# A change to a kernel

A Trainium2 kernel in Tile. Each change is traced through the code before it is run; then its result is given, and at the end why.

## The inputs

From the reference program:

~~~python
kernel_name = 'mk_adaln_ffn_d1_seqx_r4_50c2d7'
_drawn_inputs = setup_inputs
def setup_inputs(seed: int=0):
    np.random.seed(seed)
    _w = jnp.asarray
    def _rec_inputs():
        import jax
        import jax.numpy as jnp
        _rk = jax.random.key(seed)
        x = -1.394e-06 + 0.9999 * jax.random.normal(jax.random.fold_in(_rk, 1), (16, 256, 512), jnp.float32)
        _lenS = 256 - jax.random.randint(jax.random.fold_in(_rk, 7), (16,), 0, max(1, 256 // 4) + 1, jnp.int32)
        _lenS2 = 256 - jax.random.randint(jax.random.fold_in(_rk, 8), (16,), 0, max(1, 256 // 4) + 1, jnp.int32)
        cond_2048 = -0.00499425 + 1.0058 * jax.random.normal(jax.random.fold_in(_rk, 11), (16, 512), jnp.float32)
        return (x, cond_2048)
    x, cond_2048 = _rec_inputs()
    def _L0_cond_setup():
        import jax, jax.numpy as jnp
        import numpy as np
        B, T, D = (16, 128, 512)
        key = jax.random.key(seed)
        k0, k1, k2, k3 = jax.random.split(key, 4)
        scale = 1.0 / np.sqrt(D)
        return {'initial_state': jax.random.normal(k0, (B, D), jnp.float32), 'inputs': jax.random.normal(k1, (B, T, D), jnp.float32), 'W_ih': jax.random.normal(k2, (D, 3 * D), jnp.float32) * scale, 'W_hh': jax.random.normal(k3, (D, 3 * D), jnp.float32) * scale, 'b_ih': jnp.zeros((3 * D,), jnp.float32), 'b_hh': jnp.zeros((3 * D,), jnp.float32)}
    _L0_cond_all = _L0_cond_setup()
    _L0_cond_in = {k: v for k, v in _L0_cond_all.items() if k in ('W_ih', 'W_hh', 'b_ih', 'b_hh')}
    del _L0_cond_all
    def _L0_ffn_setup():
        import jax, jax.numpy as jnp
        import numpy as np
        NUM_EXPERTS = 16
        C = 1.0
        key = jax.random.key(seed)
        k1, k2, k3 = jax.random.split(key, 3)
        b, s, h = (4, 512, 512)
        return {'x': jax.random.normal(k1, (b, s, h), dtype=jnp.float32), 'router_w': jax.random.normal(k2, (h, NUM_EXPERTS), dtype=jnp.float32) * 0.02, 'router_b': jnp.zeros((NUM_EXPERTS,), dtype=jnp.float32), 'expert_w': jax.random.normal(k3, (h, h), dtype=jnp.float32) * 0.02, 'expert_b': jnp.zeros((h,), dtype=jnp.float32)}
    _L0_ffn_all = _L0_ffn_setup()
    _L0_ffn_in = {k: v for k, v in _L0_ffn_all.items() if k in ('router_w', 'router_b', 'expert_w', 'expert_b')}
    del _L0_ffn_all
    return {'x': x, 'cond_2048': cond_2048, 'L0_cond_W_ih': _L0_cond_in['W_ih'], 'L0_cond_W_hh': _L0_cond_in['W_hh'], 'L0_cond_b_ih': _L0_cond_in['b_ih'], 'L0_cond_b_hh': _L0_cond_in['b_hh'], 'L0_ffn_router_w': _L0_ffn_in['router_w'], 'L0_ffn_router_b': _L0_ffn_in['router_b'], 'L0_ffn_expert_w': _L0_ffn_in['expert_w'], 'L0_ffn_expert_b': _L0_ffn_in['expert_b']}
def setup_inputs(seed=0):
    import zlib
    import numpy as np
    out = dict(_drawn_inputs(seed))
    spreads = {'L0_cond_b_ih': (0.0, 0.8),
     'L0_cond_b_hh': (0.0, 0.8),
     'L0_ffn_router_b': (0.0, 0.8),
     'L0_ffn_expert_b': (0.0, 0.718)}
    factors = {'cond_2048': 8.0, 'L0_cond_W_hh': 4.561, 'L0_ffn_router_w': 3.627}
    for name, (base, spread) in spreads.items():
        noise = np.random.default_rng([zlib.crc32(name.encode()), seed]).standard_normal(out[name].shape)
        drawn = base * np.exp(spread * noise) if base else spread * noise
        out[name] = jnp.asarray(drawn.astype(out[name].dtype))
    for name, factor in factors.items():
        out[name] = (out[name] * factor).astype(out[name].dtype)
    return out
~~~

## The kernel

This version passes the check below.

~~~python
from contextlib import ExitStack
import concourse.bass as bass
import concourse.tile as tile
from concourse import mybir
from concourse.masks import make_identity
from concourse._compat import with_exitstack
F32 = mybir.dt.float32
BF16 = mybir.dt.bfloat16
F16 = mybir.dt.float16
I32 = mybir.dt.int32
AF = mybir.ActivationFunctionType
ALU = mybir.AluOpType
AX = mybir.AxisListType
@with_exitstack
def kernel_body(
    ctx: ExitStack,
    tc: tile.TileContext,
    x: bass.AP,
    cond: bass.AP,
    w_ih: bass.AP,
    w_hh: bass.AP,
    b_ih: bass.AP,
    b_hh: bass.AP,
    router_w: bass.AP,
    router_b: bass.AP,
    expert_w: bass.AP,
    expert_b: bass.AP,
    out: bass.AP,
):
    nc = tc.nc
    B, T, D = x.shape
    E = router_w.shape[1]
    P = 128
    QD = 32
    KC = D // P
    TG = P // B
    NG = T // TG
    TOPK = min(B * T // E, B * T)
    const = ctx.enter_context(tc.tile_pool(name="const", bufs=1))
    xs = const.tile([P, NG, D], F32, name="xs")
    ht = const.tile([P, NG, KC, P], F32, name="ht")
    HD = D // 2
    ewr = const.tile([P, KC, E + D], F32, name="ewr")
    lg = const.tile([P, E, NG], F32, name="lg")
    eb = const.tile([P, D], F32, name="eb")
    tot = const.tile([P, NG], F32, name="tot")
    QG = NG * E // P
    GH = P // E
    NQ = T // 4
    N_EARLY = 10
    ident = const.tile([P, P], F32, name="ident")
    same_f = const.tile([P, P], F32, name="same_f")
    same_h = const.tile([P, P], F16, name="same_h")
    row_of = const.tile([P, GH], F32, name="row_of")
    ones_b = const.tile([P, B], F32, name="ones_b")
    zero = xs[:, NG - 1, D - P // 2 :].bitcast(BF16)
    nc.gpsimd.memset(zero, 0.0)
    make_identity(nc, ident)
    def make_masks():
        nc.gpsimd.memset(ones_b, 1.0)
        shift = GH.bit_length() - 1
        at = xs[:, 10, 0:3].bitcast(I32)
        nc.gpsimd.iota(at[:, 0:1], pattern=[[0, 1]], base=0, channel_multiplier=1)
        nc.vector.tensor_single_scalar(at[:, 1:2], at[:, 0:1], shift, ALU.logical_shift_right)
        nc.vector.tensor_single_scalar(at[:, 2:3], at[:, 0:1], GH - 1, ALU.bitwise_and)
        at_f = xs[:, 11, 0:3]
        nc.vector.tensor_copy(at_f, at)
        to_i = xs[:, 11, P : 3 * P].bitcast(I32).rearrange("p (o e h) -> p o e h", o=2, h=GH)
        nc.gpsimd.iota(to_i[:, 0, :, :], pattern=[[1, E], [0, GH]], base=0, channel_multiplier=0)
        nc.gpsimd.iota(to_i[:, 1, :, :], pattern=[[0, E], [1, GH]], base=0, channel_multiplier=0)
        to = xs[:, 10, P : 3 * P].rearrange("p (o n) -> p o n", o=2)
        nc.vector.tensor_copy(to, to_i.rearrange("p o e h -> p o (e h)"))
        nc.vector.tensor_scalar(same_f, to[:, 0, :], at_f[:, 1:2], None, ALU.is_equal)
        nc.vector.tensor_copy(same_h, same_f)
        nc.vector.tensor_scalar(row_of, to[:, 1, 0:GH], at_f[:, 2:3], None, ALU.is_equal)
    def begin_sums(bank):
        n = bank.shape[-1]
        nc.tensor.matmul(
            bank, zero, zero[:, 0:E].unsqueeze(1).to_broadcast([P, n // E, E]), start=True, stop=True
        )
    early_groups = list(range(N_EARLY))
    late_groups = [g for g in range(NG) if g not in early_groups]
    AHEAD = 6
    RING = NG - 5
    def wide(g):
        return ht[:, g, :, :].rearrange("p k d -> p (k d)")
    ps_m = ctx.enter_context(tc.tile_pool(name="ps_m", bufs=2, space=bass.MemoryType.PSUM))
    def late_part(g, pe, k, cols):
        for j in range(KC):
            q = slice(QD * j, QD * (j + 1))
            nc.tensor.matmul(
                pe[q, cols],
                ht[:, g, k, q],
                ewr[:, k, E:][:, cols],
                start=False,
                stop=(k == KC - 1),
                tile_position=(0, QD * j),
                skip_group_check=True,
            )
    whole, halves_d = slice(0, D), [slice(0, HD), slice(HD, D)]
    quarters = [slice(P * i, P * (i + 1)) for i in range(KC)]
    late_items = [(g, whole) for g in late_groups[:-1]] + [(late_groups[-1], half) for half in halves_d]
    late = []
    late_sums = {}
    late_done = []
    gated = []
    def late_begin(pool):
        g, cols = late_items[len(late_done) + len(late)]
        pe = pool.tile([P, D], F32, name="pe", tag="pe")
        nc.scalar.copy(pe[:, cols], eb[:, cols])
        late.append(pe)
    def late_parts():
        for i, (g, cols) in enumerate(late_items):
            pe = late[0]
            for k in range(KC):
                for part in [cols] if gated or cols != whole else quarters:
                    late_part(g, pe, k, part)
                    if k == KC - 1 and part.stop == cols.stop:
                        if i + 2 < len(late_items):
                            late_begin(ps_m if (i + 2) % 6 < 2 else late_pool[0])
                        late.pop(0)
                        late_done.append((g, cols))
                        if gated:
                            late_sums[g, cols.start] = pe
                        else:
                            nc.scalar.copy(wide(g), pe)
                    yield
    late_pool = []
    parts = late_parts()
    def expert_for(n):
        for _ in range(n):
            next(parts, None)
    with (
        tc.tile_pool(name="wts", bufs=1) as wts,
        tc.tile_pool(name="xa", bufs=1) as xap,
        tc.tile_pool(name="xT", bufs=2) as xtp,
        tc.tile_pool(name="gates", bufs=1) as gp,
        tc.tile_pool(name="states", bufs=1) as sp,
        tc.tile_pool(name="ps_g", bufs=1, space=bass.MemoryType.PSUM) as ps_g,
    ):
        hs = sp.tile([P, KC, 2 * TG + 1, B], F32, name="hs")
        def slot(s):
            return 1 + (s - 1) % (2 * TG) if s else 0
        wih = wts.tile([P, KC, 3, D], F32, name="wih")
        whh = wts.tile([P, KC, 3, D], F32, name="whh")
        bias = wts.tile([P, 4, P], F32, name="bias")
        ring = xs[:, RING:, :].rearrange("p g d -> p (g d)")[:, 0 : AHEAD * 3 * P].rearrange(
            "p (s g d) -> p s g d", g=3, d=P
        )
        W2 = 3 * D // 2
        C2 = 3 * P // 2
        spare = xs[:, RING:, :].rearrange("p g d -> p (g d)")[:, AHEAD * 3 * P : AHEAD * 3 * P + C2]
        t_flat = xs[:, RING - 9 : RING, :].rearrange("p g d -> p (g d)").rearrange(
            "p (t k n) -> p t k n", t=3, n=W2
        )
        t1, t2, nt4 = (t_flat[:, i] for i in range(3))
        sums = xs[:, RING - 10, :].rearrange("p (i m n) -> p i m n", i=4, m=2)
        rb = wts.tile([P, E], F32, name="rb")
        b_raw = xs[0:2, 3:6, :]
        b_n = xs[0:1, 6, :]
        c0 = xs[0:B, 7, :]
        ones = wts.tile([2, QD], F32, name="ones")
        nc.vector.memset(ones, 1.0)
        r_bank, n_bank, z_bank, x_bank0, x_bank1, l_bank = banks = [
            ps_g.tile([P, D], F32, name=f"gates{i}") for i in range(6)
        ]
        rr, hn, zz = ([bank[:, P * i : P * (i + 1)] for i in range(2)] for bank in (r_bank, n_bank, z_bank))
        lgt = l_bank[:, 0:P]
        def quadrant(j, m=QD):
            return slice(QD * j, QD * j + m)
        def columns(ap, j):
            return ap.rearrange("p (c j i) -> p j c i", j=KC, i=QD)[:, j]
        xT = {}
        def load_xa(g, xa, j, qs):
            for o in range(2):
                q = QD * j + B * o
                qs[o].dma_start(
                    out=xa[q : q + B],
                    in_=x[:, g * TG + o : (g + 1) * TG : 2, j * P : (j + 1) * P],
                )
        def load_x(g, j, s):
            cols = slice(j * P, (j + 1) * P)
            nc.gpsimd.tensor_copy(xs[0:1, g, cols][:, 0:1], hs[0:1, 0, slot(s), 0:1])
            nc.sync.dma_start(out=xs[:, g, cols], in_=x[:, g * TG : (g + 1) * TG, cols])
        def new_xa():
            return xap.tile([P, TG // 2, P], F32, name="xa")
        def turn_x(g, xa, pairs=slice(0, TG // 2)):
            if g not in xT:
                xT[g] = xtp.tile([P, TG // 2, P], F32, name="xt")
            nc.vector.transpose(
                xT[g][:, pairs, :].rearrange("p q (c r) -> p q c r", c=KC),
                xa[:, pairs, :].rearrange("p q (i c) -> p q c i", c=KC),
            )
        queues = (nc.sync, nc.scalar)
        ET = mybir.EngineType
        dummy = gp.tile([1, 1], F32, name="dummy")
        with tc.manual_schedule(engines={ET.SP, ET.Activation, ET.Pool}):
            def load_gate(gate, queue):
                queue.dma_start(
                    out=whh[:, :, gate, :],
                    in_=w_hh[:, gate * D : (gate + 1) * D].rearrange("(c p) n -> p c n", c=KC),
                )
            def load_k(k, queue):
                queue.dma_start(
                    out=wih[:, k].rearrange("p g d -> p (g d)"),
                    in_=w_ih.rearrange("(p c) n -> p c n", c=KC)[:, k, :],
                )
            nc.gpsimd.dma_start(out=c0, in_=cond)
            nc.sync.dma_start(out=xs[:, 0, :], in_=x[:, 0:TG, :])
            load_k(0, nc.scalar)
            load_k(1, nc.sync)
            load_k(2, nc.scalar)
            load_k(3, nc.sync)
            load_gate(0, nc.scalar)
            load_gate(2, nc.sync)
            load_gate(1, nc.scalar)
            nc.sync.dma_start(out=xs[:, 1, :], in_=x[:, TG : 2 * TG, :])
            nc.scalar.activation(dummy, ones[0:1, 0:1], AF.Sigmoid)
            for dst, src in (
                (b_raw[0:1], b_ih.rearrange("(o g d) -> o g d", o=1, d=D)),
                (b_raw[1:2], b_hh.rearrange("(o g d) -> o g d", o=1, d=D)),
                (b_n, b_hh[2 * D :].rearrange("(o d) -> o d", o=1)),
            ):
                nc.gpsimd.dma_start(out=dst, in_=src)
            nc.sync.dma_start(out=ewr[:, :, E:], in_=expert_w.rearrange("(c p) n -> p c n", c=KC))
            nc.sync.dma_start(out=ewr[:, :, 0:E], in_=router_w.rearrange("(c p) n -> p c n", c=KC))
            nc.gpsimd.dma_start(out=rb, in_=router_b.rearrange("(o e) -> o e", o=1).to_broadcast([P, E]))
            nc.sync.dma_start(out=eb, in_=expert_b.rearrange("(o d) -> o d", o=1).to_broadcast([P, D]))
        def biases(bank):
            for i, rows in enumerate((b_raw[:, 0, :], b_raw[:, 1, :], b_raw[0:1, 2, :], b_n)):
                for j in range(KC):
                    nc.tensor.matmul(
                        bank[quadrant(j), P * i : P * (i + 1)],
                        ones[0 : rows.shape[0]],
                        columns(rows, j),
                        start=False,
                        stop=True,
                        tile_position=(0, QD * j),
                        skip_group_check=True,
                    )
        turned = gp.tile([P, P], F32, name="nT")
        def of_step(ap, odd):
            return ap.rearrange("p (c q b) -> p c q b", q=2, b=B)[:, :, odd, :]
        def gather(g, k):
            n = TG - 1 if g == NG - 1 else TG
            at = slot(g * TG + 1)
            nc.scalar.copy(
                ht[:, g, k, :].rearrange("p (b t) -> p b t", t=TG)[:, :, 0:n],
                hs[:, k, at : at + n, :].rearrange("p t b -> p b t"),
            )
        def logits(pl, ks, groups=range(KC), t=slice(0, TG)):
            by_t = lambda ap: ap.rearrange("p (b t) -> p b t", t=TG)[:, :, t]
            for k in ks:
                for g in groups:
                    q = quadrant(g % KC, E)
                    n = slice(0, P) if t == slice(0, TG) else None
                    nc.tensor.matmul(
                        pl[q, n] if n else by_t(pl[q]),
                        ewr[:, k, 0:E],
                        ht[:, g, k, n] if n else by_t(ht[:, g, k, :]),
                        start=False,
                        stop=(k == KC - 1),
                        tile_position=(0, QD * (g % KC)),
                        skip_group_check=True,
                    )
        def last_logits(pl):
            j = KC - 1
            for k in range(KC):
                nc.tensor.matmul(
                    pl[quadrant(j, E)].rearrange("p (b t) -> p b t", t=TG)[:, :, TG - 1],
                    ewr[:, k, 0:E],
                    hs[:, k, slot(T), :],
                    start=False,
                    stop=(k == KC - 1),
                    tile_position=(0, QD * j),
                    skip_group_check=True,
                )
                if k == KC // 2 - 1:
                    expert_for(1)
        def less_max(h, pl):
            l = gp.tile([P, KC, QD], F32, name="l")
            nc.vector.transpose(l.rearrange("p c e -> p (c e)"), pl)
            nc.vector.tensor_tensor(
                l[:, :, 0:E], l[:, :, 0:E], rb.unsqueeze(1).to_broadcast([P, KC, E]), ALU.add
            )
            mx = gp.tile([P, KC], F32, name="mx")
            nc.vector.tensor_reduce(mx, l[:, :, 0:E], AX.X, ALU.max)
            nc.vector.tensor_tensor(
                lg[:, :, KC * h : KC * (h + 1)],
                l[:, :, 0:E].rearrange("p c e -> p e c"),
                mx.unsqueeze(1).to_broadcast([P, E, KC]),
                ALU.subtract,
            )
        def softmax(gs, stage):
            w = lg[:, :, gs]
            if stage == 0:
                nc.scalar.activation(w, w, AF.Exp)
            elif stage == 1:
                nc.vector.tensor_reduce(tot[:, gs], w.rearrange("p e g -> p g e"), AX.X, ALU.add)
            elif stage == 2:
                nc.vector.reciprocal(tot[:, gs], tot[:, gs])
            else:
                n = gs.stop - gs.start
                nc.vector.tensor_tensor(w, w, tot[:, gs].unsqueeze(1).to_broadcast([P, E, n]), ALU.mult)
        pes = {}
        def expert_begin(g):
            pes[g] = ps_m.tile([P, D], F32, name="pe", tag="pe")
            nc.scalar.copy(pes[g], eb)
        def expert(g, k, cols):
            for j in range(KC):
                nc.tensor.matmul(
                    pes[g][quadrant(j), cols],
                    ht[:, g, k, quadrant(j)],
                    ewr[:, k, E:][:, cols],
                    start=False,
                    stop=(k == KC - 1),
                    tile_position=(0, QD * j),
                    skip_group_check=True,
                )
        def expert_done(g, half):
            d = slice(HD * half, HD * (half + 1))
            nc.vector.tensor_copy(wide(g)[:, d], pes[g][:, d])
        def preset_first(p):
            nc.scalar.copy(rr[p % 2], ring[:, p % AHEAD, 0, :])
        def preset_rest(p):
            nc.scalar.copy(hn[p % 2], bias[:, 3, :])
            if p % (KC * TG // 2) == TG + 1:
                nc.scalar.copy(
                    lgt.rearrange("p (c e) -> p c e", e=QD),
                    zero.rearrange("p (c e) -> p c e", c=KC),
                )
            nc.scalar.copy(zz[p % 2], ring[:, p % AHEAD, 1, :])
        def x_part(p, k, bank, gates=slice(0, 3), start=True):
            g, pair = divmod(p, TG // 2)
            lhs = xT[g][:, pair, QD * k : QD * (k + 1)]
            at = slice(P * gates.start, P * gates.stop)
            for j in range(KC):
                nc.tensor.matmul(
                    bank[quadrant(j), at],
                    lhs,
                    columns(wih[:, k, gates, :].rearrange("p g d -> p (g d)"), j),
                    start=start and k == 0,
                    stop=(k == KC - 1),
                    tile_position=(0, QD * j),
                    skip_group_check=True,
                )
        def x_done(p, bank):
            nc.vector.tensor_tensor(
                ring[:, p % AHEAD, :, :], bank[:, 0 : 3 * P].rearrange("p (g d) -> p g d", d=P), bias[:, 0:3, :], ALU.add
            )
        low, high = slice(0, W2), slice(W2, 2 * W2)
        flat = lambda k: wih[:, k].rearrange("p g d -> p (g d)")
        bias_f = bias.rearrange("p i d -> p (i d)")
        c_sum, b_sum = (x_bank0[:, C2 * i : C2 * (i + 1)] for i in range(2))
        a_sum, d_sum = (x_bank1[:, C2 * i : C2 * (i + 1)] for i in range(2))
        e_sum = l_bank[:, P : P + C2]
        def mixes(part):
            b11, b12 = (wih[:, 0:2].rearrange("p k g d -> p k (g d)")[:, :, cols] for cols in (low, high))
            b21, b22 = (wih[:, 2:4].rearrange("p k g d -> p k (g d)")[:, :, cols] for cols in (low, high))
            dst, one, other = ((t1, b12, b11), (t2, b22, t1), (nt4, b21, t2), (b12, b22, b12))[part]
            nc.gpsimd.tensor_tensor(dst, one, other, ALU.subtract)
        def x_sums(g):
            of = xT[g].rearrange("p (m o) d -> p m o d", o=2)
            a11, a12, a21, a22 = (of[:, :, o, P // 2 * h : P // 2 * (h + 1)] for o in range(2) for h in range(2))
            s1, s2, s3, s4 = (sums[:, i] for i in range(4))
            nc.vector.tensor_tensor(s1, a21, a22, ALU.add)
            nc.vector.tensor_tensor(s2, s1, a11, ALU.subtract)
            nc.vector.tensor_tensor(s3, a11, a21, ALU.subtract)
            nc.vector.tensor_tensor(s4, a12, s2, ALU.subtract)
        def x_of(quad, o, h):
            g, m = divmod(quad, 2)
            return xT[g][:, 2 * m + o, P // 2 * h : P // 2 * (h + 1)]
        def x_product(i, quad):
            s_of = lambda n: sums[:, n - 1, quad % 2]
            at = lambda h, cols: [flat(2 * h + k)[:, cols] for k in range(2)]
            of = lambda t: [t[:, k] for k in range(2)]
            dst, lhs, rows = {
                1: lambda: (a_sum, x_of(quad, 0, 0), at(0, low)),
                2: lambda: (a_sum, x_of(quad, 0, 1), at(1, low)),
                3: lambda: (c_sum, s_of(4), at(1, high)),
                4: lambda: (d_sum, x_of(quad, 1, 1), of(nt4)),
                5: lambda: (e_sum, s_of(1), of(t1)),
                6: lambda: (b_sum, s_of(2), of(t2)),
                7: lambda: (b_sum, s_of(3), at(0, high)),
            }[i]()
            for k in range(2):
                for j in range(KC):
                    nc.tensor.matmul(
                        dst[quadrant(j)],
                        lhs[:, QD * k : QD * (k + 1)],
                        columns(rows[k], j),
                        start=False,
                        stop=(k == 1),
                        tile_position=(0, QD * j),
                        skip_group_check=True,
                    )
        def ring_of(quad, o, at=0):
            return ring[:, (2 * quad + o) % AHEAD].rearrange("p g d -> p (g d)")[:, at : at + C2]
        def x_rest(quad):
            one, two = (ring_of(quad, o, C2) for o in range(2))
            nc.vector.tensor_tensor(two, b_sum, one, ALU.add)
            nc.vector.tensor_tensor(one, c_sum, one, ALU.add)
        def h_part(s, gate, ks):
            p, odd = divmod(s, 2)
            m = QD if odd else B
            dst, gate_ = {"r": (rr[p % 2], 0), "z": (zz[p % 2], 1), "n": (hn[p % 2], 2)}[gate]
            for k in ks:
                lhs = hs[:, k, slot(s) - odd : slot(s) + 1, :].rearrange("p t b -> p (t b)")
                for j in range(KC):
                    nc.tensor.matmul(
                        dst[quadrant(j, m)],
                        lhs,
                        columns(whh[:, k, gate_, :], j),
                        start=False,
                        stop=(k == KC - 1),
                        tile_position=(0, QD * j),
                        skip_group_check=True,
                    )
        idles = [ps_m.tile([P, D], F32, name="idle", tag="pe") for _ in range(2)]
        def keep_clock(n, banks=idles):
            for i in range(n):
                begin_sums(banks[i % len(banks)])
        with tc.manual_schedule(engines={ET.PE, ET.Activation, ET.DVE, ET.Pool}):
            make_masks()
            for bank in banks:
                begin_sums(bank)
            keep_clock(8)
            held = (r_bank, n_bank, z_bank, x_bank0, x_bank1)
            def spread_x(g, bank):
                xT[g] = xtp.tile([P, TG // 2, P], F32, name="xt")
                for c in range(KC):
                    nc.tensor.transpose(bank[:, P * c : P * (c + 1)], xs[:, g, c::KC], ident)
                for q in range(TG // 2):
                    to = xT[g][:, q, :].rearrange("p (c o b) -> p c o b", c=KC, b=B)
                    nc.vector.tensor_copy(
                        to, bank.rearrange("p (c b t) -> p c t b", c=KC, t=TG)[:, :, 2 * q : 2 * q + 2, :]
                    )
            spread_x(0, idles[0])
            keep_clock(2, (idles[1],))
            for k in range(KC):
                for p in range(KC):
                    x_part(p, k, held[p], start=False)
                if k == 1:
                    mixes(0)
                elif k == 3:
                    for part in range(1, 4):
                        mixes(part)
                if k == 1:
                    for c in range(KC):
                        nc.tensor.transpose(
                            idles[1][:, B * c : B * (c + 1)], c0[:, P * c : P * (c + 1)], ident[0:B, 0:B]
                        )
                    nc.vector.tensor_copy(
                        hs[:, :, 0, :], idles[1][:, 0 : KC * B].rearrange("p (k b) -> p k b", b=B)
                    )
                elif k == 2:
                    biases(l_bank)
                    nc.vector.tensor_copy(bias, l_bank.rearrange("p (g d) -> p g d", d=P))
            spread_x(1, idles[0])
            nc.scalar.copy(a_sum, bias_f[:, 0:C2])
            nc.vector.tensor_tensor(spare, bias_f[:, C2 : 2 * C2], bias_f[:, 0:C2], ALU.subtract)
            for p in range(KC):
                x_done(p, held[p])
                if p == 0:
                    preset_first(0)
                elif p == 2:
                    preset_rest(0)
            x_sums(1)
            keep_clock(2)
        first, second = range(KC // 2), range(KC // 2, KC)
        with tc.manual_schedule(engines={ET.PE, ET.Activation, ET.DVE, ET.Pool, ET.SP}):
            seen = gp.tile([1, 8], F32, name="seen")
            units = [
                (g, k, cols)
                for g in early_groups
                for cols in (slice(0, 3 * P), slice(3 * P, D))
                for k in range(KC)
            ]
            due = 0
            done = []
            copied = 0
            for s in range(T):
                p, odd = divmod(s, 2)
                g, c = divmod(s, TG)
                for ks in (first, second):
                    h_part(s, "r", ks)
                    h_part(s, "n", ks)
                h_part(s, "z", range(KC))
                q4, quad = s % 4, s // 4 + 2
                r = gp.tile([P, P], F32, name=f"r{odd}")
                nc.scalar.activation(r, rr[p % 2], AF.Sigmoid)
                if not odd and p < T // 2 - 1:
                    preset_first(p + 1)
                nc.vector.tensor_copy(seen[0:1, s % 8 : s % 8 + 1], r[0:1, 0:1])
                late_four = q4 == 0 and 2 < quad <= NQ
                if late_four:
                    x_product(4, quad - 1)
                if quad < NQ:
                    for i in ((1,), (2, 5), (6,), (7, 3))[q4]:
                        x_product(i, quad)
                apart = g > KC and g % KC == 1 and c in (2, 6)
                if apart:
                    logits(lgt, (c // 2 - 1, c // 2) if c == 2 else (2, 3), range(g - 5, g - 1))
                elif s > 2 * TG:
                    if quad < NQ:
                        due += 3 if q4 == 2 else 0
                    else:
                        due += 3 if late_four else 6
                while units and units[0][0] in pes:
                    g_, k, cols = units[0]
                    n = (cols.stop - cols.start) // P
                    if n > due:
                        break
                    due -= n
                    units.pop(0)
                    expert(g_, k, cols)
                    if (k, cols.stop) == (KC - 1, D):
                        done += [(g_, 0), (g_, 1)]
                if s == T - 2:
                    logits(lgt, range(KC), range(NG - KC, NG - 1))
                if s == T - 1:
                    logits(lgt, range(KC), range(NG - 1, NG), slice(0, TG - 1))
                if s >= T - 2:
                    expert_for(4)
                halves = [
                    (half, slice(QD * ks[0], QD * (ks[-1] + 1)), slice(ks[0], ks[-1] + 1))
                    for half, ks in enumerate((first, second))
                ]
                t, nT, zT = (
                    [gp.tile([P, P // 2], F32, name=f"{name}{half}") for half in range(2)]
                    for name in (f"t{odd}", "nT", "zT")
                )
                u, v = (
                    [gp.tile([P, KC // 2, B], F32, name=f"{name}{half}") for half in range(2)]
                    for name in ("u", "v")
                )
                zs = [gp.tile([P, P // 2], F32, name=f"zs{odd}{half}") for half in range(2)]
                for half, cols, ks in halves:
                    nc.vector.tensor_tensor(t[half], r[:, cols], hn[p % 2][:, cols], ALU.mult)
                for half, cols, ks in halves:
                    nc.vector.tensor_tensor(t[half], t[half], ring[:, p % AHEAD, 2, cols], ALU.add)
                for half, cols, ks in halves:
                    nc.scalar.activation(t[half], t[half], AF.Tanh)
                    nc.scalar.activation(zs[half], zz[p % 2][:, cols], AF.Sigmoid)
                if not odd and p < T // 2 - 1:
                    preset_rest(p + 1)
                if late_four:
                    nc.scalar.copy(ring_of(quad - 1, 1), d_sum)
                if quad < NQ:
                    if q4 == 0:
                        nc.scalar.copy(b_sum, a_sum)
                        nc.scalar.copy(e_sum, spare)
                    elif q4 == 1:
                        nc.scalar.copy(ring_of(quad, 0), a_sum)
                        nc.scalar.copy(a_sum, bias_f[:, 0:C2])
                    elif q4 == 2:
                        nc.scalar.copy(c_sum, b_sum)
                        nc.scalar.copy(ring_of(quad, 0, C2), e_sum)
                    else:
                        nc.scalar.copy(d_sum, b_sum)
                if g == NG - 1:
                    if c < KC:
                        gather(g - 1, c)
                elif g and c % 2:
                    gather(g - 1, c // 2)
                if (
                    len(pes) < N_EARLY
                    and len(pes) - copied <= (1 if units and units[0][0] in pes else 0)
                    and (q4 == 2 or quad >= NQ)
                    and s >= TG
                    and (not pes or units[0][0] not in pes or units[0][2].start)
                ):
                    expert_begin(len(pes))
                def turn_n(half):
                    nc.vector.transpose(nT[half], t[half])
                def turn_z(half):
                    nc.vector.transpose(zT[half], zs[half])
                def less_n(half):
                    nc.vector.tensor_tensor(
                        u[half], hs[:, halves[half][2], slot(s), :], of_step(nT[half], odd), ALU.subtract
                    )
                def by_z(half):
                    nc.vector.tensor_tensor(v[half], u[half], of_step(zT[half], odd), ALU.mult)
                def plus_n(half):
                    nc.vector.tensor_tensor(
                        hs[:, halves[half][2], slot(s + 1), :], v[half], of_step(nT[half], odd), ALU.add
                    )
                for f, half in (
                    (turn_n, 0), (turn_z, 0), (less_n, 0), (turn_n, 1), (by_z, 0),
                    (turn_z, 1), (plus_n, 0), (less_n, 1), (by_z, 1), (plus_n, 1),
                ):
                    f(half)
                if q4 == 3 and quad < NQ:
                    x_rest(quad)
                if apart and c == 6:
                    less_max(g // KC - 1, lgt)
                if done and s > 6 * TG and (c in (1, 2, 4) or quad >= NQ):
                    g_, half = done.pop(0)
                    expert_done(g_, half)
                    copied += half
                if c == 0 and 0 < g < NG - 1:
                    x_sums(g + 1)
                elif c in (5, 6) and g + 2 < NG:
                    turn_x(g + 2, xa_next, slice(2 * (c - 5), 2 * (c - 4)))
                if c >= KC:
                    if 1 < g < RING - 10:
                        load_x(g, c - KC, s)
                elif g + 2 < NG:
                    if c == 0:
                        xa_next = new_xa()
                    nc.gpsimd.tensor_copy(xa_next[quadrant(c), 0, 0:1], hs[quadrant(c), 0, slot(s), 0:1])
                    load_xa(g + 2, xa_next, c, (nc.sync, nc.sync))
                if s > T - TG:
                    for g_ in range(RING - 10 + 2 * (c - 1), min(RING, RING - 10 + 2 * c)):
                        nc.gpsimd.tensor_copy(xs[0:1, g_, 0:1], hs[0:1, 0, slot(s), 0:1])
                        nc.sync.dma_start(out=xs[:, g_, :], in_=x[:, g_ * TG : (g_ + 1) * TG, :])
                if s == T - 2:
                    for k in range(KC):
                        gather(NG - 1, k)
                if s in (T - 4, T - 2):
                    late_begin(ps_m)
            assert not units and not done
            last_logits(lgt)
            nc.vector.tensor_copy(
                ht[:, NG - 1, :, :].rearrange("p k (b t) -> p k b t", t=TG)[:, :, :, TG - 1], hs[:, :, slot(T), :]
            )
            for g in range(RING, NG):
                nc.sync.dma_start(out=xs[:, g, :], in_=x[:, g * TG : (g + 1) * TG, :])
            expert_for(6)
            old, new = slice(0, NG - KC), slice(NG - KC, NG)
            softmax(old, 0)
            less_max(NG // KC - 1, lgt)
            softmax(old, 1)
            softmax(new, 0)
            softmax(old, 2)
            softmax(new, 1)
            softmax(new, 2)
            softmax(old, 3)
            softmax(new, 3)
    with (
        tc.tile_pool(name="route", bufs=1) as rt,
        tc.tile_pool(name="work", bufs=2) as wk,
        tc.tile_pool(name="ps_s", bufs=1, space=bass.MemoryType.PSUM) as ps_s,
        tc.tile_pool(name="ps_n", bufs=1, space=bass.MemoryType.PSUM) as ps_n,
        tc.tile_pool(name="ps_e", bufs=4, space=bass.MemoryType.PSUM) as ps_e,
    ):
        late_pool.append(ps_e)
        sT = rt.tile([P, QG * P], F32, name="sT")
        ge = rt.tile([P, QG * P], BF16, name="ge")
        at_least = rt.tile([P, QG * P], F32, name="at_least")
        by_row = lambda ap: ap.rearrange("p (q b t) -> p b q t", q=QG, b=B)
        by_step = lambda ap: ap.rearrange("p b (q t) -> p b q t", q=QG)
        def count(at, name):
            cnt = wk.tile([P, 1], F16, name=name)
            with nc.allow_low_precision("whole numbers up to a row's length, exact in float16"):
                nc.vector.tensor_scalar(
                    ge, sT, at.bitcast(F32), None, ALU.is_ge, ALU.add, accum_out=cnt
                )
            return cnt
        def by_bits(known, high, low, counts, meanwhile):
            below = (1 << low) - 1
            cand = wk.tile([P, 1], I32, name="cand")
            nc.vector.memset(cand, known | 1 << high)
            for bit in range(high, low - 1, -1):
                cnt = count(cand, "cnt")
                n = counts[:, bit - low : bit - low + 1]
                nc.tensor.matmul(n, same_h, cnt, start=True, stop=True)
                meanwhile(bit)
                off = wk.tile([P, 1], I32, name="off")
                nc.vector.tensor_scalar(off, n, float(TOPK), float(1 << bit), ALU.is_lt, ALU.mult)
                nxt = wk.tile([P, 1], I32, name="cand")
                if bit == low and not below:
                    nc.vector.tensor_tensor(nxt, cand, off, ALU.bitwise_xor)
                else:
                    nc.vector.scalar_tensor_tensor(
                        nxt, cand, 1 << (bit - 1) if bit > low else below, off,
                        ALU.bitwise_or, ALU.bitwise_xor,
                    )
                cand = nxt
            return cand
        def above(counts):
            n = counts.shape[-1]
            too_few = rt.tile([P, n], F32, name="too_few")
            nc.vector.tensor_copy(too_few, counts)
            nc.vector.scalar_tensor_tensor(too_few, too_few, float(TOPK), too_few, ALU.is_lt, ALU.mult)
            room = rt.tile([P, 1], F32, name="room")
            nc.vector.tensor_reduce(room, too_few, AX.X, ALU.max)
            nc.vector.tensor_scalar(room, room, -1.0, float(TOPK), ALU.mult, ALU.add)
            return room
        def sum_weights(q, pg):
            nc.tensor.matmul(pg[:, q, :], at_least[:, q * P : (q + 1) * P], row_of, start=True, stop=True)
        def gate_of(pg):
            gate = rt.tile([P, NG], F32, name="gate")
            nc.vector.tensor_copy(
                gate.rearrange("p (h q) -> p h q", q=QG), pg.rearrange("p q h -> p h q")
            )
            return gate
        def store(g, sums, gate, cols=whole):
            nc.vector.scalar_tensor_tensor(
                xs[:, g, cols], sums[:, cols], gate[:, g : g + 1], xs[:, g, cols], ALU.mult, ALU.add
            )
            nc.sync.dma_start(out=out[:, g * TG : (g + 1) * TG, cols], in_=xs[:, g, cols])
        HIGH, LOW, KNOWN = 27, 13, 3 << 28
        NTOP = 8
        flag = rt.tile([1, 1], I32, name="flag")
        order = rt.tile([P, NTOP], F32, name="order")
        for i in range(NTOP):
            nc.gpsimd.memset(order[:, i : i + 1], float(i + 1))
        with tc.manual_schedule(engines={ET.PE, ET.Activation, ET.DVE}):
            bank = ps_s.tile([P, D], F32, name="bank", tag="s")
            ps = bank[:, 0 : (KC - 1) * P].rearrange("p (c d) -> p c d", d=P)
            by_counts = lambda n: bank[:, (KC - 1) * P : (KC - 1) * P + n]
            pg = bank[:, 0 : QG * GH].rearrange("p (q h) -> p q h", h=GH)
            ps_last = ps_n.tile([P, P], F32, name="ps_last", tag="n")
            lg_f = lg.rearrange("p e g -> p (e g)")
            for c in range(KC - 1):
                nc.tensor.transpose(ps[:, c, :], lg_f[:, c :: KC], ident)
            nc.tensor.transpose(ps_last, lg_f[:, KC - 1 :: KC], ident)
            by_block = sT.rearrange("p (q c i) -> p c q i", q=QG, c=KC)
            nc.scalar.copy(by_block[:, 0 : KC - 1], ps[:, 0 : KC - 1, :].rearrange("p c (q i) -> p c q i", q=QG))
            nc.vector.tensor_copy(by_block[:, KC - 1], ps_last.rearrange("p (q i) -> p q i", q=QG))
            expert_for(5)
            counts = by_counts(HIGH - LOW + 1)
            top = by_bits(KNOWN, HIGH, LOW, counts, lambda bit: expert_for(6))
            nc.vector.scalar_tensor_tensor(at_least, sT, top.bitcast(F32), sT, ALU.is_le, ALU.mult)
            most = rt.tile([P, NTOP], F32, name="most")
            nc.vector.max(out=most, in_=at_least)
            spread = rt.tile([P, GH, NTOP], F32, name="spread")
            nc.vector.tensor_tensor(
                spread,
                row_of.unsqueeze(2).to_broadcast([P, GH, NTOP]),
                most.unsqueeze(1).to_broadcast([P, GH, NTOP]),
                ALU.mult,
            )
            expert_for(4)
            all_most = ps_n.tile([P, GH * NTOP], F32, name="all_most", tag="n")
            nc.tensor.matmul(all_most, same_f, spread.rearrange("p h n -> p (h n)"), start=True, stop=True)
            expert_for(6)
            room = above(counts)
            nc.vector.max(out=most, in_=all_most)
            kth = rt.tile([P, 1], F32, name="kth")
            nc.vector.scalar_tensor_tensor(
                order, order, room, most, ALU.is_equal, ALU.mult, accum_out=kth
            )
            for q in range(QG):
                part = slice(q * P, (q + 1) * P)
                nc.vector.scalar_tensor_tensor(at_least[:, part], sT[:, part], kth, sT[:, part], ALU.is_ge, ALU.mult)
                sum_weights(q, pg)
                if q % 2:
                    expert_for(2)
            gate = gate_of(pg)
            gated.append(True)
            items = [(g, whole) for g in early_groups] + late_items
            for i, (g, cols) in enumerate(items):
                while g in late_groups and (g, cols) not in late_done:
                    expert_for(1)
                step = i - (len(items) - 6)
                if step == 1:
                    n = ps_n.tile([P, 1], F32, name="n", tag="n")
                    nc.tensor.matmul(n, same_h, cnt, start=True, stop=True)
                elif step == 2:
                    n_wrong = ps_n.tile([1, 1], F32, name="n_wrong", tag="n")
                    nc.tensor.matmul(n_wrong, wrong, wrong, start=True, stop=True)
                store(g, late_sums.get((g, cols.start), wide(g)), gate, cols)
                if step == 0:
                    cnt = count(kth, "cnt")
                elif step == 1:
                    wrong = wk.tile([P, 1], F16, name="wrong")
                    nc.vector.tensor_scalar(wrong, n, float(TOPK), None, ALU.not_equal)
                elif step == 2:
                    nc.vector.tensor_copy(flag, n_wrong)
        again = nc.values_load(flag, min_val=0, max_val=P)
        with tc.If(again > 0):
            before_f = rt.tile([P, P], F32, name="before_f")
            of_row = rt.tile([P, 1], F32, name="of_row")
            steps = rt.tile([P, GH], F32, name="steps")
            for h in range(GH):
                nc.gpsimd.memset(steps[:, h : h + 1], float(h))
            nc.vector.tensor_tensor(steps, steps, row_of, ALU.mult)
            nc.vector.tensor_reduce(of_row, steps, AX.X, ALU.add)
            for h in range(GH):
                nc.gpsimd.memset(before_f.rearrange("p (e h) -> p e h", h=GH)[:, :, h], float(h))
            nc.vector.tensor_scalar(before_f, before_f, of_row, None, ALU.is_gt)
            nc.vector.tensor_tensor(before_f, before_f, same_f, ALU.mult)
            keep = rt.tile([P, B, QG * TG], F32, name="keep")
            nc.gpsimd.memset(keep, 1.0)
            nc.gpsimd.memset(keep[:, :, 0:1], 0.0)
            for g in range(NG):
                nc.sync.dma_start(out=xs[:, g, :], in_=x[:, g * TG : (g + 1) * TG, :])
            counts = by_counts(30)
            kth = by_bits(0, 29, 0, counts, lambda bit: None).bitcast(F32)
            eq = rt.tile([P, B, QG * TG], F32, name="eq")
            nc.vector.tensor_scalar(by_step(eq), by_row(sT), kth, None, ALU.is_equal)
            rank = rt.tile([P, B, QG * TG], F32, name="rank")
            nc.vector.tensor_tensor_scan(
                rank.rearrange("p b t -> p (b t)"),
                keep.rearrange("p b t -> p (b t)"),
                eq.rearrange("p b t -> p (b t)"),
                0.0,
                ALU.mult,
                ALU.add,
            )
            row = rt.tile([P, B], F32, name="row")
            nc.vector.tensor_scalar(row, rank[:, :, QG * TG - 1], -1.0, None, ALU.mult)
            upto = rt.tile([P, B], F32, name="upto")
            nc.vector.tensor_tensor_scan(upto, ones_b, row, 0.0, ALU.mult, ALU.add)
            nc.vector.tensor_tensor(upto, upto, row, ALU.subtract)
            n_first = ps_n.tile([P, B], F32, name="n_first", tag="n")
            nc.tensor.matmul(n_first, before_f, row, start=True, stop=False)
            nc.tensor.matmul(n_first, same_f, upto, start=False, stop=True)
            nc.vector.scalar_tensor_tensor(at_least, sT, kth, sT, ALU.is_ge, ALU.mult)
            nc.vector.tensor_tensor(rank, rank, eq, ALU.mult)
            last = rt.tile([P, B], F32, name="last")
            nc.vector.tensor_scalar(last, n_first, above(counts), 0.0, ALU.add, ALU.max)
            nc.vector.tensor_tensor(
                rank, rank, last.unsqueeze(2).to_broadcast([P, B, QG * TG]), ALU.is_le
            )
            for q in range(QG):
                nc.vector.tensor_tensor(
                    by_row(at_least)[:, :, q, :], by_step(rank)[:, :, q, :], by_row(at_least)[:, :, q, :], ALU.mult
                )
                sum_weights(q, pg)
            gate = gate_of(pg)
            for g in range(NG):
                sums = wide(g)
                if (g, 0) in late_sums:
                    sums = ps_e.tile([P, D], F32, name="pe", tag="pe")
                    nc.scalar.copy(sums, eb)
                    for k in range(KC):
                        late_part(g, sums, k, whole)
                store(g, sums, gate)
_INS = [
    "x", "cond_2048", "L0_cond_W_ih", "L0_cond_W_hh", "L0_cond_b_ih", "L0_cond_b_hh",
    "L0_ffn_router_w", "L0_ffn_router_b", "L0_ffn_expert_w", "L0_ffn_expert_b",
]
_OUTS = [((16, 256, 512), "float32")]
def kernel(**inputs):
    import numpy as _np
    import concourse.bacc as _bacc
    import concourse.tile as _tile
    from concourse import mybir as _mybir
    from concourse.bass_utils import run_bass_kernel_spmd as _run
    nc = _bacc.Bacc("TRN2", target_bir_lowering=False, num_devices=1)
    arrays, args = {}, []
    for name in _INS:
        a = _np.ascontiguousarray(inputs[name])
        arrays[f"in_{name}_dram"] = a
        args.append(nc.dram_tensor(f"in_{name}_dram", a.shape, _mybir.dt.from_np(a.dtype), kind="ExternalInput").ap())
    for i, (shape, dtype) in enumerate(_OUTS):
        dt = _mybir.dt.from_np(_np.dtype(dtype))
        args.append(nc.dram_tensor(f"out_{i}_dram", shape, dt, kind="ExternalOutput").ap())
    with _tile.TileContext(nc) as tc:
        kernel_body(tc, *args)
    r = _run(nc, [arrays], core_ids=[0])
    got = tuple(r.results[0][f"out_{i}_dram"] for i in range(len(_OUTS)))
    return got[0]
~~~

## The check

Each version is built for the chip and then run in the instruction-level simulator with its race detector on. The run must end, and the outputs must be finite and agree with the reference within bounds. A version can fail by a data race, a semaphore race, a deadlock, NaN or inf, wrong values, a read of memory that it has not written, or a refusal by the build. The simulator fills memory that was never written with NaN and refuses most reads of bytes that still belong to an earlier tile. Tile gives a tile its slot at its first write; tiles of one tag take their slots in the order in which the code first writes them, while other ready work may be reordered; a deadlock over slots is found when the kernel is built.

## Change 1, to the kernel above

~~~diff
--- before.py
+++ after.py
@@ -116,14 +116,14 @@
                 for part in [cols] if gated or cols != whole else quarters:
                     late_part(g, pe, k, part)
                     if k == KC - 1 and part.stop == cols.stop:
-                        if i + 2 < len(late_items):
-                            late_begin(ps_m if (i + 2) % 6 < 2 else late_pool[0])
                         late.pop(0)
                         late_done.append((g, cols))
                         if gated:
                             late_sums[g, cols.start] = pe
                         else:
                             nc.scalar.copy(wide(g), pe)
+                        if i + 2 < len(late_items):
+                            late_begin(ps_m if i < 1 or (i + 5) % 6 > 3 else late_pool[0])
                     yield
     late_pool = []
     parts = late_parts()
@@ -207,14 +207,14 @@
                 )
             nc.gpsimd.dma_start(out=c0, in_=cond)
             nc.sync.dma_start(out=xs[:, 0, :], in_=x[:, 0:TG, :])
-            load_k(0, nc.scalar)
-            load_k(1, nc.sync)
-            load_k(2, nc.scalar)
-            load_k(3, nc.sync)
-            load_gate(0, nc.scalar)
-            load_gate(2, nc.sync)
-            load_gate(1, nc.scalar)
-            nc.sync.dma_start(out=xs[:, 1, :], in_=x[:, TG : 2 * TG, :])
+            nc.scalar.dma_start(out=xs[:, 1, :], in_=x[:, TG : 2 * TG, :])
+            load_k(0, nc.sync)
+            load_k(1, nc.scalar)
+            load_k(2, nc.sync)
+            load_k(3, nc.scalar)
+            load_gate(0, nc.sync)
+            load_gate(2, nc.scalar)
+            load_gate(1, nc.sync)
             nc.scalar.activation(dummy, ones[0:1, 0:1], AF.Sigmoid)
             for dst, src in (
                 (b_raw[0:1], b_ih.rearrange("(o g d) -> o g d", o=1, d=D)),
@@ -222,10 +222,16 @@
                 (b_n, b_hh[2 * D :].rearrange("(o d) -> o d", o=1)),
             ):
                 nc.gpsimd.dma_start(out=dst, in_=src)
-            nc.sync.dma_start(out=ewr[:, :, E:], in_=expert_w.rearrange("(c p) n -> p c n", c=KC))
-            nc.sync.dma_start(out=ewr[:, :, 0:E], in_=router_w.rearrange("(c p) n -> p c n", c=KC))
             nc.gpsimd.dma_start(out=rb, in_=router_b.rearrange("(o e) -> o e", o=1).to_broadcast([P, E]))
-            nc.sync.dma_start(out=eb, in_=expert_b.rearrange("(o d) -> o d", o=1).to_broadcast([P, D]))
+        def load_expert(part, s):
+            first = eb[0:1, 0:1] if part == KC else ewr[0:1, part, 0:1]
+            nc.gpsimd.tensor_copy(first, hs[0:1, 0, slot(s), 0:1])
+            if part == KC:
+                nc.sync.dma_start(out=eb, in_=expert_b.rearrange("(o d) -> o d", o=1).to_broadcast([P, D]))
+            else:
+                rows = slice(P * part, P * (part + 1))
+                nc.sync.dma_start(out=ewr[:, part, 0:E], in_=router_w[rows, :])
+                nc.sync.dma_start(out=ewr[:, part, E:], in_=expert_w[rows, :])
         def biases(bank):
             for i, rows in enumerate((b_raw[:, 0, :], b_raw[:, 1, :], b_raw[0:1, 2, :], b_n)):
                 for j in range(KC):
@@ -436,6 +442,7 @@
                         to, bank.rearrange("p (c b t) -> p c t b", c=KC, t=TG)[:, :, 2 * q : 2 * q + 2, :]
                     )
             spread_x(0, idles[0])
+            spread_x(1, idles[1])
             keep_clock(2, (idles[1],))
             for k in range(KC):
                 for p in range(KC):
@@ -456,16 +463,15 @@
                 elif k == 2:
                     biases(l_bank)
                     nc.vector.tensor_copy(bias, l_bank.rearrange("p (g d) -> p g d", d=P))
-            spread_x(1, idles[0])
-            nc.scalar.copy(a_sum, bias_f[:, 0:C2])
-            nc.vector.tensor_tensor(spare, bias_f[:, C2 : 2 * C2], bias_f[:, 0:C2], ALU.subtract)
+                    nc.scalar.copy(a_sum, bias_f[:, 0:C2])
+                    nc.vector.tensor_tensor(spare, bias_f[:, C2 : 2 * C2], bias_f[:, 0:C2], ALU.subtract)
+                    x_sums(1)
             for p in range(KC):
                 x_done(p, held[p])
                 if p == 0:
                     preset_first(0)
                 elif p == 2:
                     preset_rest(0)
-            x_sums(1)
             keep_clock(2)
         first, second = range(KC // 2), range(KC // 2, KC)
         with tc.manual_schedule(engines={ET.PE, ET.Activation, ET.DVE, ET.Pool, ET.SP}):
@@ -491,7 +497,7 @@
                 nc.scalar.activation(r, rr[p % 2], AF.Sigmoid)
                 if not odd and p < T // 2 - 1:
                     preset_first(p + 1)
-                nc.vector.tensor_copy(seen[0:1, s % 8 : s % 8 + 1], r[0:1, 0:1])
+                nc.vector.tensor_copy(seen[0:1, s % 8 : s % 8 + 1], hn[p % 2][0:1, 0:1])
                 late_four = q4 == 0 and 2 < quad <= NQ
                 if late_four:
                     x_product(4, quad - 1)
@@ -541,6 +547,7 @@
                     nc.vector.tensor_tensor(t[half], t[half], ring[:, p % AHEAD, 2, cols], ALU.add)
                 for half, cols, ks in halves:
                     nc.scalar.activation(t[half], t[half], AF.Tanh)
+                for half, cols, ks in halves:
                     nc.scalar.activation(zs[half], zz[p % 2][:, cols], AF.Sigmoid)
                 if not odd and p < T // 2 - 1:
                     preset_rest(p + 1)
@@ -586,8 +593,8 @@
                         hs[:, halves[half][2], slot(s + 1), :], v[half], of_step(nT[half], odd), ALU.add
                     )
                 for f, half in (
-                    (turn_n, 0), (turn_z, 0), (less_n, 0), (turn_n, 1), (by_z, 0),
-                    (turn_z, 1), (plus_n, 0), (less_n, 1), (by_z, 1), (plus_n, 1),
+                    (turn_n, 0), (turn_n, 1), (less_n, 0), (turn_z, 0), (less_n, 1),
+                    (by_z, 0), (turn_z, 1), (plus_n, 0), (by_z, 1), (plus_n, 1),
                 ):
                     f(half)
                 if q4 == 3 and quad < NQ:
@@ -614,6 +621,8 @@
                     for g_ in range(RING - 10 + 2 * (c - 1), min(RING, RING - 10 + 2 * c)):
                         nc.gpsimd.tensor_copy(xs[0:1, g_, 0:1], hs[0:1, 0, slot(s), 0:1])
                         nc.sync.dma_start(out=xs[:, g_, :], in_=x[:, g_ * TG : (g_ + 1) * TG, :])
+                if 0 < s < KC + 2:
+                    load_expert(s - 1, s)
                 if s == T - 2:
                     for k in range(KC):
                         gather(NG - 1, k)
@@ -626,7 +635,7 @@
             )
             for g in range(RING, NG):
                 nc.sync.dma_start(out=xs[:, g, :], in_=x[:, g * TG : (g + 1) * TG, :])
-            expert_for(6)
+            expert_for(12)
             old, new = slice(0, NG - KC), slice(NG - KC, NG)
             softmax(old, 0)
             less_max(NG // KC - 1, lgt)
@@ -719,7 +728,7 @@
             by_block = sT.rearrange("p (q c i) -> p c q i", q=QG, c=KC)
             nc.scalar.copy(by_block[:, 0 : KC - 1], ps[:, 0 : KC - 1, :].rearrange("p c (q i) -> p c q i", q=QG))
             nc.vector.tensor_copy(by_block[:, KC - 1], ps_last.rearrange("p (q i) -> p q i", q=QG))
-            expert_for(5)
+            expert_for(2)
             counts = by_counts(HIGH - LOW + 1)
             top = by_bits(KNOWN, HIGH, LOW, counts, lambda bit: expert_for(6))
             nc.vector.scalar_tensor_tensor(at_least, sT, top.bitcast(F32), sT, ALU.is_le, ALU.mult)
~~~

### Trace

1. Hunks in order.
- `late_parts`: `late_begin` moves after `late.pop(0)`, `late_done.append` and the copy into `wide(g)`; new pool condition. Touches tag `pe` in `ps_m` (2 slots) and `ps_e` (4 slots), `late_pool`.
- Prologue DMAs: `xs[:, 1, :]` moves early; `wih` and `whh` loads swap queues.
- Loads of `ewr` and `eb` move into `load_expert`, each after a GpSimd write of one element.
- `spread_x(1, idles[1])` follows `spread_x(0, idles[0])`: PSUM `idles[1]`, `xT[1]`.
- `nc.scalar.copy(a_sum, ...)`, `spare` and `x_sums(1)` move into the `k == 2` branch, before the k = 3 matmuls and the `x_done` loop: `x_bank1`, `spare`, `sums`.
- `seen` reads `hn[p % 2]` in `n_bank` instead of `r`.
- Tanh and Sigmoid loops split.
- VectorE step order changes.
- `load_expert(s - 1, s)` for s = 1..5.
- `expert_for(6)` becomes 12; `expert_for(5)` becomes 2.

2. Constants: B = 16, T = 256, D = 512, E = 16, KC = 4, TG = 8, NG = 32, C2 = 192, RING = 27. `held = (r_bank, n_bank, z_bank, x_bank0, x_bank1)`. `a_sum, d_sum = (x_bank1[:, C2 * i : C2 * (i + 1)] ...)`, so `a_sum` is `x_bank1[:, 0:192]`, which is `held[4]`.

3. Does the moved copy into `a_sum` land in a bank that is still accumulating? The loop `for p in range(KC): x_part(p, k, held[p], start=False)` runs p = 0..3 and writes `r_bank`, `n_bank`, `z_bank`, `x_bank0`. `x_done(p, held[p])` reads the same four. `x_bank1` is not among them. Its only earlier writer is `begin_sums(bank)`, with `start=True` over all 512 columns and 128 partitions, which sets the written-bits. `keep_clock` writes only `idles`. The first reader is `nc.scalar.copy(b_sum, a_sum)` at s = 0, after `x_product(1, 2)` accumulates onto the seeded bias. The Trainium skill, page "PSUM — Partial Sum Buffer", states that ScalarE writes leave the bits alone and that a later matmul without the first flag adds where the bit is set. The seed therefore survives, and `range(KC)` closes the suspicion.

4. Inputs of the moved lines. `bias_f` is a view of `bias`, written by `nc.vector.tensor_copy(bias, l_bank...)` one line above. `spare` is `xs[:, 27:]` flat columns 2304..2496, just past `ring` (0..2304). That is group 31, columns 256..448.

5. Does `spare` overlap `zero`? `zero = xs[:, NG - 1, D - P // 2 :]` covers columns 448..512 of group 31. `spare` ends at 448, so the two are disjoint.

6. `x_sums(1)` reads `xT[1]`, now written by `spread_x(1, idles[1])` before the k loop. It writes `sums = xs[:, 17, :]`. `t_flat` covers groups 18..26 and the mask scratch uses groups 10 and 11, so nothing overlaps. Tag `xt` has 2 slots: `xT[0]` and `xT[1]` fill them. `xT[2]` is first written at s = 5, after the last `xT[0]` read in the prologue.

7. `idles[1]` in code order: `begin_sums` from `keep_clock(8)`, four transposes, four VectorE copies into `xT[1]`, `keep_clock(2, (idles[1],))`, then the `c0` transposes at k = 1 and the copy into `hs`. All are accesses of one tile, so Tile makes the zeroing matmuls wait for the copies. The source `xs[:, 1, :]` is loaded by the moved DMA, which stands earlier in the code. Do the written-bits matter for `idles[1]` as a bank? In the old code `idles[0]` took both spreads and ended on `begin_sums`. The final `keep_clock(2)` still runs `begin_sums` on both banks, setting all bits before `expert_begin` reuses the two slots with `start=False` matmuls.

8. DMA queues. All loads remain plain fp32 copies on `nc.sync` or `nc.scalar`, each of `load_k(0..3)` and `load_gate(0, 2, 1)` appearing once. Readers wait on completion through Tile, whichever queue issues.

9. `load_expert`. s = 1..4 give part 0..3 with rows 0:128 up to 384:512 into `ewr[:, part, ...]`, matching `"(c p) n -> p c n"`; shapes [128, 16] and [128, 512]. s = 5 gives `part == KC` and loads `eb`. The GpSimd copy reads `hs[0:1, 0, slot(s), 0:1]`, written by `plus_n(0)` at step s − 1, and touches SBUF only. Its target `ewr[0:1, part, 0:1]` lies inside `0:E` and is overwritten by the router DMA, a write-after-write on one tile. First read of `eb`: `expert_begin` needs `s >= TG` and `q4 == 2`, so s = 10. First reads of `ewr` need `pes`, hence later. `ET.SP` and `ET.Pool` are in this block's schedule, and the waits point only backwards to step s − 1.

10. `seen` from `hn`. A VectorE read of one PSUM input is legal. `hn[p % 2]` was seeded by `preset_rest` and accumulated by `h_part(s, "n", ks)`. Its neighbours in `n_bank` are the matmuls before it and the ScalarE `preset_rest(p + 1)` into the other column block; Tile serialises same-bank pairs of two engines within one tile. For odd s the group has stopped at k = 3 as well. `seen` is never read.

11. VectorE order: `less_n(0)` follows `turn_n(0)`, `by_z(0)` follows `less_n(0)` and `turn_z(0)`, `plus_n(0)` follows `by_z(0)`; for half 1, `less_n(1)`, `turn_z(1)`, `by_z(1)`, `plus_n(1)` are in order. `less_n` reads `slot(s)` and `plus_n` writes `slot(s + 1)`. Each Sigmoid writes its own `zs[half]` before `turn_z`.

12. Index in `late_begin`. It uses `len(late_done) + len(late)`. While item i runs, the lists hold i and 2 entries. After pop and append they hold i + 1 and 1. The sum is i + 2 either way.

13. Pool choice. `late_items` has 21 + 2 = 23 items. `(i + 5) % 6 > 3` holds for i % 6 = 5 or 0, so `ps_m` serves items 0, 1, 2, 7, 8, 13, 14, 19, 20, and `ps_e` serves 3..6, 9..12, 15..18, 21, 22. Item 2 needs item 0's slot. It is begun at i = 0 after `nc.scalar.copy(wide(g), pe)`, the last access of item 0, on the same engine. The moved `late_begin` is what avoids a slot cycle there.

14. Is `late_pool[0]` used while the list is empty? Ungated items take 16 yields. Before the second block: 4 + 4 + 1 + 12 = 21 yields. Item 0 ends at yield 16 and takes `ps_m`. Item 1 ends at yield 32, after `late_pool.append(ps_e)`.

15. Yields before `gated.append(True)`: 21 + 2 + 15 × 6 + 4 + 6 + 2 + 2 = 127. Items 0..6 take 112. Item 7 has run 15 parts: k = 0..2 whole and three quarters of k = 3. The list `quarters` for k = 3 was chosen before gating, so the fourth quarter runs on resumption, with `part.stop == cols.stop`. The item goes to `late_sums`, holding all 16 parts. Each of `ht[:, g, k, q]` is read before any write to `wide(g)`.

16. Slots after gating. Item i stays live until its `store`. The end of item 7 begins item 9 in `ps_e`, whose occupants 3..6 were copied out. The end of 8 begins 10, of 9 begins 11, of 10 begins 12: four `ps_e` slots, with item 9 in item 3's. The end of 11 begins 13 in `ps_m`, after `store` of 7; 14 follows the store of 8. Item 15 begins at the end of 13 and needs only one of 9..12 stored, all done. Items 19, 20 follow the stores of 13, 14; items 21, 22 follow those of 15..18. No begin waits on a later store.

17. Bits on `ps_e` banks: they reuse banks of `ps_g`, each set by `begin_sums`. This diff adds no `start=True` matmul to those banks. Banks in the second block: 2 + 1 + 1 + 4 = 8. Item 2 now uses the slot left by item 0, whose bits matmuls set.

18. Weighing. No place leads to a fault. The riskiest new access is the ScalarE write into `a_sum` in the middle of the prologue accumulation, closed by `for p in range(KC)`, which never reaches `held[4]`. The next riskiest is item 2's slot, closed by `late_begin` following the copy into `wide(g)`. The version is expected to pass.

Verdict before the run: it passes the check (chance of passing: 80 in 100).

### Result

The version passed the check.

## Why change 1 passed

A near version deadlocked:

~~~text
DeadlockException: Deadlock detected!
Tile pe_26993 (needed by I-26994, InstTensorCopy from kernel.py::110) is waiting for a slot of tag 'pe' (without tag= or offset=, a tile's tag is its name) of pool 'ps_m' (bufs=2); all of that tag's slots are held by pe_26642, pe_26848.
If the tiles on a line above must be live at the same time, raise bufs= for their tag or give some of them another tag.
  line 861, in kernel: with _tile.TileContext(nc) as tc:
~~~

From that version to this one:

~~~diff
--- before.py
+++ after.py
@@ -117,6 +117,4 @@
                     late_part(g, pe, k, part)
                     if k == KC - 1 and part.stop == cols.stop:
-                        if i + 2 < len(late_items):
-                            late_begin(ps_m if i < 1 or (i + 5) % 6 > 3 else late_pool[0])
                         late.pop(0)
                         late_done.append((g, cols))
@@ -125,4 +123,6 @@
                         else:
                             nc.scalar.copy(wide(g), pe)
+                        if i + 2 < len(late_items):
+                            late_begin(ps_m if i < 1 or (i + 5) % 6 > 3 else late_pool[0])
                     yield
     late_pool = []
~~~

The rule comes from the code and the message: tag `pe` in `ps_m` has `bufs=2`, so a third tile's first write must follow the last access of one of the two holders.

`late_begin(ps_m)` at `s in (T - 4, T - 2)` fills both slots with items 0 and 1. Before the second block there are 4 + 4 + 1 + 12 = 21 yields, so item 0 ends at yield 16, while `late_pool` is empty. `i < 1` sends item 2 to `ps_m`. Item 0's last access is `nc.scalar.copy(wide(g), pe)`, and `late_begin` now follows it, so the slot is freed first.

In the near version `late_begin` stands above that copy. Its `nc.scalar.copy(pe[:, cols], eb[:, cols])` waits for a slot ahead of the releasing copy, both on ScalarE inside `manual_schedule`. Item 1's release stands later still. The message reports this wait: pe_26993, needed by I-26994, with slots held by pe_26642 and pe_26848, likely items 2, 0 and 1. The build gave no program.

The kernel before the change also had `late_begin` first. There `(i + 2) % 6 < 2` sent item 2 to `ps_e`, and 4 + 4 + 1 + 6 = 15 yields left item 0 unfinished until that pool existed. The chip was not run.

The trace in hindsight. Step 13 decided it: it placed item 2 in `ps_m` and named the moved `late_begin` as what avoids the slot cycle, which the near version's deadlock confirms. Step 18 ranked this second, behind `a_sum`.

Step 8 is false as worded: "All loads remain plain fp32 copies on `nc.sync` or `nc.scalar`". Five loads stand on `nc.gpsimd`: `c0`, the three bias rows and `rb`. The finding is unaffected. The counts 21, 23, 112 and 127 recount correctly.

"Item 9 in item 3's" in step 16 is a guess about slot choice. The build, which finds a deadlock over slots, settles the slot doubts. The pass settles the written-bit doubts for the simulator only.

To carry over. When a change sends a new tile to a pool tag whose slots are all held, count the live tiles at its first write. Check that the access freeing a slot, where it is on the same engine as that write, stands earlier in that engine's fixed order.
